# A change to a kernel

A Trainium2 kernel in raw Bass. Each change is traced through the code before it is run; then its result is given, and at the end why.

## The inputs

From the reference program:

~~~python
kernel_name = 'mk_xattn_ffn_d2_seqx_r8_2d5807'
~~~

The reference program's inputs, by name, type and shape:

~~~text
x: float32 [32, 128, 128]
ctx_1024: float32 [32, 128, 128]
L0_xattn_Wq: float32 [128, 128]
L0_xattn_Wk: float32 [128, 128]
L0_xattn_Wv: float32 [128, 128]
L0_xattn_Wo: float32 [128, 128]
L0_ffn_Wg: float32 [128, 8]
L0_ffn_bg: float32 [8]
L0_ffn_W1: float32 [8, 128, 256]
L0_ffn_b1: float32 [8, 256]
L0_ffn_W2: float32 [8, 256, 128]
L0_ffn_b2: float32 [8, 128]
L1_xattn_q_w: float32 [128, 128]
L1_xattn_q_b: float32 [128]
L1_xattn_k_w: float32 [128, 128]
L1_xattn_k_b: float32 [128]
L1_xattn_v_w: float32 [128, 128]
L1_xattn_v_b: float32 [128]
L1_xattn_o_w: float32 [128, 128]
L1_xattn_o_b: float32 [128]
L1_ffn_W1: float32 [512, 128]
L1_ffn_b1: float32 [512]
L1_ffn_W2: float32 [128, 512]
L1_ffn_b2: float32 [128]
~~~

## The kernel

This version passes the check below. Parts that the changes do not touch are left out, as marked.

~~~python
from contextlib import ExitStack
import concourse.bass as bass
from concourse import mybir
F32 = mybir.dt.float32
BF16 = mybir.dt.bfloat16
U32 = mybir.dt.uint32
U16 = mybir.dt.uint16
ACT = mybir.ActivationFunctionType
ALU = mybir.AluOpType
AX = mybir.AxisListType
B, S, D = 32, 128, 128
H = 16
DH = D // H
E = 8
HID = 256
NCH = HID // 128
G = 4
NG = B // G
F = 512
FC = F // 128
WINDOW = 64
EPS = 1e-5
QB = 127.0
MAGIC = 1.5 * 2.0 ** 23
SLOT = 64
ROWS = 6 * DH
Q_L, K_L = 4, 3
# ... lines 28 to 66 left out
def build(nc, t, out):
    ctx = ExitStack()
    with ctx:
        def sb(name, shape, dt=F32):
            return ctx.enter_context(nc.sbuf_tensor(name, shape, dt))
        def ps(name, shape, dt=F32):
            return ctx.enter_context(nc.psum_tensor(name, shape, dt))
        def sem(name):
            return ctx.enter_context(nc.semaphore(name))
        X = sb("X", [128, B, D])
        ctxT = sb("ctxT", [128, B, S])
        ident = sb("ident", [128, 128])
        identb = sb("identb", [128, 128], BF16)
        rope_c = [sb(f"rope_c{i}", [128, 2, DH]) for i in range(2)]
        rope_s = [sb(f"rope_s{i}", [128, 2, DH]) for i in range(2)]
        pick = sb("pick", [128, H, 128], BF16)
        mask = sb("mask", [128, 2, 128], BF16)
        iota = sb("iota", [128, E])
        ones = sb("ones", [1, 128])
        wq = [sb(f"wq{i}", [128, D]) for i in range(2)]
        wkv = [sb(f"wkv{i}", [128, 2 * D]) for i in range(2)]
        wo = [sb(f"wo{i}", [128, D]) for i in range(2)]
        qkvb = sb("qkvb", [1, 3 * D])
        ob = sb("ob", [1, D])
        wg = sb("wg", [128, E])
        bg = sb("bg", [1, E])
        w1 = sb("w1", [128, E, HID])
        b1 = sb("b1", [128, E, NCH])
        w2 = sb("w2", [128, E, NCH, D])
        b2 = sb("b2", [E, D])
# ... lines 97 to 122 left out
        QT = [sb(f"QT{i}", [128, H // 2, 128], BF16) for i in range(2)]
        KT = [sb(f"KT{i}", [128, H // 2, 128], BF16) for i in range(2)]
        V = [sb(f"V{i}", [128, H, 32]) for i in range(4)]
# ... lines 126 to 128 left out
        PT = [sb(f"PT{i}", [128, H // 2, 128]) for i in range(2)]
# ... lines 130 to 132 left out
        onT = sb("onT", [128, 128])
        xg = sb("xg", [128, G, D])
        xgT = [sb(f"xgT{i}", [128, G, 128]) for i in range(2)]
        logit = sb("logit", [128, G, E])
        top = sb("top", [128, G, 8])
        topi = sb("topi", [128, G, 8], U32)
        topf = sb("topf", [128, G, 8])
# ... lines 140 to 148 left out
        combT = [sb(f"combT{i}", [E, G, 128]) for i in range(2)]
        hid = [[sb(f"hid{i}{c}", [128, G, 128]) for c in range(NCH)] for i in range(2)]
# ... lines 151 to 166 left out
        M = [ps(f"M{i}", [128, 512]) for i in range(4)]
        Mb = [m[:, :].bitcast(BF16) for m in M]
        loaded_first = sem("loaded_first")
        loaded_x = sem("loaded_x")
        loaded = sem("loaded")
        consts_pool = sem("consts_pool")
        wabs_ready = sem("wabs_ready")
        wsum_ps = sem("wsum_ps")
        wstep = sem("wstep")
        w_ternary = sem("w_ternary")
        out_done = [sem(f"out_done{i}") for i in range(2)]
        LOADS_FIRST, LOADS_X, LOADS = 16 * 9, 16 * 3, 16 * 20
        stats_ready = [sem(f"stats_ready{i}") for i in range(4)]
        ln_step = [sem(f"ln_step{i}") for i in range(4)]
        ln_ready = [sem(f"ln_ready{i}") for i in range(4)]
        LN_STEPS = 7
        CONSTS = 13
        WARM_UP = 16
        layers = [AttentionEvents(sem, L) for L in range(2)]
        m_xg = sem("m_xg")
        m_xgT_ps = sem("m_xgT_ps")
        m_xgT_sb = sem("m_xgT_sb")
        m_logit_ps = sem("m_logit_ps")
        m_logit_sb = sem("m_logit_sb")
        m_top = sem("m_top")
        m_carry = sem("m_carry")
# ... lines 193 to 201 left out
        m_y_added = sem("m_y_added")
        GATE_STEPS = 9
# ... lines 204 to 223 left out
        def after(eng, s, v):
            if not isinstance(v, int) or v > 0:
                eng.wait_ge(s, v)
        def one(tensor, n):
            return tensor[:, bass.ds(n, 1)].rearrange("p a b -> p (a b)")
        def pipeline(eng, L, step):
            FIRST, LAST, LOOP0, TURNS = -5, B, 3, (5, 6)[L]
            def peeled(n):
                step(n, n % 4, lambda k: 0 <= n + k < B)
            for n in range(FIRST, LOOP0):
                peeled(n)
            if eng is nc.tensor:
                keep_warm(layers[L])
            with eng.Fori(LOOP0, LOOP0 + 4 * (TURNS - 1) + 1, 4) as n:
                for i in range(4):
                    step(n + i, (LOOP0 + i) % 4, lambda k: True)
            for n in range(LOOP0 + 4 * TURNS, LAST + 1):
                peeled(n)
# ... lines 242 to 258 left out
        def _(sp):
            def load(counter, *pairs):
                for dst, src in pairs:
                    sp.dma_start(dst, src).then_inc(counter, 16)
            load(loaded_first, (X[:, 0:4, :], t["x"][:, 0:4, :]), (ident[:, :], t["c_ident"]),
                 (ctxT[:, 0:4, :], t["ctxT"][:, 0:4, :]), (wq[0][:, :], t["wq0"]), (wkv[0][:, :], t["wkv0"]),
                 (rope_c[0][:, :, :], t["c_rope_c0"]), (rope_s[0][:, :, :], t["c_rope_s0"]),
                 (identb[:, :].bitcast(U16), t["c_identb"]), (pick[:, :, :].bitcast(U16), t["c_pick"]))
            load(loaded_x, (X[:, 4:, :], t["x"][:, 4:, :]), (ctxT[:, 4:, :], t["ctxT"][:, 4:, :]),
                 (wo[0][:, :], t["wo0"]))
            load(loaded, (mask[:, 0, :].bitcast(U16), t["c_mask_qk"]), (mask[:, 1, :].bitcast(U16), t["c_mask_kq"]),
                 (rope_c[1][:, :, :], t["c_rope_c1"]), (rope_s[1][:, :, :], t["c_rope_s1"]),
                 (iota[:, :], t["c_iota"]), (wq[1][:, :], t["wq1"]), (wkv[1][:, :], t["wkv1"]),
                 (wo[1][:, :], t["wo1"]), (qkvb[:, :], t["qkvb"]), (ob[:, :], t["ob"]), (wg[:, :], t["wg"]),
                 (bg[:, :], t["bg"]), (w1[:, :, :], t["w1"]), (b1[:, :, :], t["b1"]), (w2[:, :, :, :], t["w2"]),
                 (b2[:, :], t["b2"]), (fw1[:, :], t["fw1"]), (fw2[:, :, :], t["fw2"]),
                 (fb1[:, :], t["fb1"].broadcast_to([128, F])), (fb2[:, :], t["fb2"].broadcast_to([128, D])))
            with sp.Fori(0, B - 1, 2) as n:
                for p in range(2):
                    sp.wait_ge(f_out, n + (p + 1))
                    sp.dma_start(out[:, bass.ds(n + p, 1), :].rearrange("p a b -> p (a b)"),
                                 yout[p][:, :]).then_inc(out_done[p], 16)
            for p in range(2):
                sp.wait_ge(out_done[p], 16 * (B // 2))
        @block.gpsimd
        def _(pool):
            pool.memset(minus_half[:, :], -0.5).then_inc(consts_pool, 1)
            pool.memset(half[:, :], 0.5).then_inc(consts_pool, 1)
            for i in range(2):
                pool.memset(stack[i][:, :, :], 0.0).then_inc(consts_pool, 1)
            for i in range(4):
                pool.memset(V[i][:, :, :], 1.0).then_inc(consts_pool, 1)
            pool.memset(msplit[:, :], 0.0).then_inc(consts_pool, 1)
            pool.memset(ones[:, :], 1.0).then_inc(consts_pool, 1)
            pool.memset(onesq[:, :], 1.0).then_inc(consts_pool, 1)
            pool.memset(absmax[:, :, :], 1.0).then_inc(consts_pool, 1)
            pool.memset(magic[:, :], MAGIC).then_inc(consts_pool, 1)
            pool.wait_ge(consts_pool, CONSTS)
            pool.wait_ge(loaded, LOADS)
            def moments(k, j):
                base = j * LN_STEPS
                at = bass.ds(j * 2, 2)
                pool.wait_ge(stats_ready[k], j * 2 + 2)
                after(pool, ln_ready[k], j * 2)
                if k > 1 and isinstance(j, int) and j == 0:
                    pool.wait_ge(ln_ready[k - 2], B)
                ln_m, ln_d, ln_q, ln_d2, ln_q2, ln_d3, ln_v = ln_tmp[k % 2]
                pool.tensor_tensor(ln_m[:, :], stats[:, at, 1], stats[:, at, 4], ALU.add).then_inc(ln_step[k], 1)
                pool.tensor_tensor(ln_d[:, :], stats[:, at, 1], stats[:, at, 4], ALU.subtract).then_inc(ln_step[k], 1)
                pool.tensor_tensor(ln_q[:, :], stats[:, at, 2], stats[:, at, 5], ALU.add).then_inc(ln_step[k], 1)
                pool.wait_ge(ln_step[k], base + 3)
                pool.tensor_tensor(mean[:, at], ln_m[:, :], half[:, 0:2], ALU.mult).then_inc(ln_ready[k], 1)
                pool.tensor_scalar(ln_d2[:, :], ln_d[:, :], 0.5, None, ALU.mult).then_inc(ln_step[k], 1)
                pool.tensor_scalar(ln_q2[:, :], ln_q[:, :], 1.0 / D, EPS, ALU.mult, ALU.add).then_inc(ln_step[k], 1)
                pool.wait_ge(ln_step[k], base + 5)
                pool.tensor_tensor(ln_d3[:, :], ln_d2[:, :], ln_d2[:, :], ALU.mult).then_inc(ln_step[k], 1)
                pool.wait_ge(ln_step[k], base + 6)
                pool.tensor_tensor(ln_v[:, :], ln_d3[:, :], ln_q2[:, :], ALU.add).then_inc(ln_step[k], 1)
                pool.wait_ge(ln_step[k], base + 7)
                pool.tensor_tensor(rstd[:, at], ln_v[:, :], minus_half[:, 0:2], ALU.pow).then_inc(ln_ready[k], 1)
            def context(a, n, p):
                after(pool, a.proj_ps, n - 1)
                pool.tensor_copy(ctx_now[p][:, :], one(ctxT, n)).then_inc(a.ctx_ready, 1)
            def contexts(a, n):
                context(a, n, 0)
                context(a, n + 1, 1)
            a = layers[0]
            pool.wait_ge(loaded_first, LOADS_FIRST)
            contexts(a, 0)
            moments(0, 0)
            moments(0, 1)
            contexts(a, 2)
            pool.wait_ge(loaded_x, LOADS_X)
            moments(0, 2)
            contexts(a, 4)
            moments(0, 3)
            contexts(a, 6)
            moments(0, 4)
            moments(1, 0)
            with pool.Fori(1, B // 2 - 4) as j:
                moments(0, j + 4)
                contexts(a, j * 2 + 6)
                moments(1, j)
# ... lines 342 to 368 left out
        def _(pe):
            def turn_xn(a, k, p):
                pe.wait_ge(a.xn_ready, k + 1)
                after(pe, a.v_copied, k)
                pe.transpose(M[0][:, 0:128], xn[p % 2][:, :], ident[:, :]).then_inc(a.xnT_ps, 1)
            def project(a, L, k, p):
                pe.wait_ge(a.ctx_ready, k + 1)
                pe.wait_ge(a.xnT_sb, k + 1)
                if L == 1:
                    pe.matmul(M[0][:, 128:512], ones[0:1, :], qkvb[0:1, :], start=True, stop=False,
                              skip_group_check=True)
                pe.matmul(M[0][:, 128:256], xnT[p % 2][:, :], wq[L][:, :], start=(L == 0), stop=True,
                          skip_group_check=True)
                pe.matmul(M[0][:, 256:512], ctx_now[p % 2][:, :], wkv[L][:, :], start=(L == 0), stop=True,
                          skip_group_check=True).then_inc(a.proj_ps, 1)
            def turn_q(a, k, p):
                pe.wait_ge(a.l_ready, k + 1)
                after(pe, a.kT_sb, k)
                for j in range(H // 2):
                    mm = pe.transpose(Mb[1][:, j * 128:(j + 1) * 128],
                                      stack[p % 2][:, 2 * j:2 * j + 2, :].rearrange("p a b -> p (a b)"),
                                      identb[:, :])
                mm.then_inc(a.qT_ps, 1)
            def turn_k(a, k, p):
                pe.wait_ge(a.qT_sb, k + 1)
# ... lines 394 to 416 left out
            def turn_max(a, k):
                pe.wait_ge(a.ms_ready, k + 1)
                after(pe, a.oT_sb, k)
                pe.transpose(Mb[2][:, 0:128], msplit[:, :], identb[:, :]).then_inc(a.mT_ps, 1)
            def scores_turned(a, L, k, p, u):
                pe.wait_ge((a.max0, a.max1)[u], k + 1)
                if u == 0:
                    pe.wait_ge(a.mT_sb, k + 1)
                masked(L, 1, pairs[u])
                for i in range(4):
                    for b in range(2):
                        r, j = 64 * b, 4 * u + i
                        pe.matmul(pairs[u][:, b, i, :], KT[p % 2][r:r + ROWS, j, :], QT[p % 2][r:r + ROWS, j, :],
                                  start=(L == 0), stop=False, skip_group_check=True)
                        mm = pe.matmul(pairs[u][:, b, i, :], pick[r:r + 64, 2 * j + b, :], mT[r:r + 64, :],
                                       start=False, stop=True, skip_group_check=True)
                mm.then_inc((a.st0_ps, a.st1_ps)[u], 1)
            def weighted(a, k, p, u):
# ... lines 435 to 444 left out
                if u == 1:
                    mm.then_inc(a.pv1, 1)
            def turn_o(a, k):
                pe.wait_ge(a.oT_sb, k + 1)
                after(pe, a.x_done, k)
                for j in range(4):
                    mm = pe.transpose(M[3][:, j * 128:(j + 1) * 128], oT[:, j, :], ident[:, :])
                mm.then_inc(a.o_ps, 1)
            def turn_on(a, k):
                pe.wait_ge(a.on_ready, k + 1)
                pe.transpose(M[3][:, 0:128], on[:, :], ident[:, :]).then_inc(a.onT_ps, 1)
            def project_out(a, L, k):
                pe.wait_ge(a.onT_sb, k + 1)
                if L == 1:
                    pe.matmul(M[3][:, 128:256], ones[0:1, :], ob[0:1, :], start=True, stop=False,
                              skip_group_check=True)
                pe.matmul(M[3][:, 128:256], onT[:, :], wo[L][:, :], start=(L == 0), stop=True,
                          skip_group_check=True).then_inc(a.y_ps, 1)
            def attention(L):
                a = layers[L]
                def step(n, p, there):
                    if there(0):
                        scores_turned(a, L, n, p, 0)
                        scores_turned(a, L, n, p, 1)
                    if there(2):
                        turn_q(a, n + 2, p + 2)
                    if there(1):
                        scores(a, L, n + 1, p + 1, 0)
                    if there(4):
                        turn_xn(a, n + 4, p + 4)
                    if there(-1):
                        turn_on(a, n - 1)
                    if there(0):
                        weighted(a, n, p, 0)
                    if there(1):
                        scores(a, L, n + 1, p + 1, 1)
                    if there(0):
                        weighted(a, n, p, 1)
                    if there(2):
                        turn_k(a, n + 2, p + 2)
                    if there(-1):
                        project_out(a, L, n - 1)
                    if there(4):
                        project(a, L, n + 4, p + 4)
                    if there(1):
                        turn_max(a, n + 1)
                    if there(0):
                        turn_o(a, n)
                if L == 0:
                    pe.wait_ge(loaded_x, LOADS_X)
                pipeline(pe, L, step)
            def moe_front(g, p):
                pe.wait_ge(m_xg, (g + 1) * G)
                after(pe, m_xgT_sb, g)
                for b in range(G):
                    mm = pe.transpose(M[0][:, b * 128:(b + 1) * 128], xg[:, b, :], ident[:, :])
                mm.then_inc(m_xgT_ps, 1)
                pe.wait_ge(m_xgT_sb, g + 1)
                after(pe, m_combT_sb, g)
                for b in range(G):
                    pe.matmul(M[1][:, b * E:(b + 1) * E], ones[0:1, :], bg[0:1, :], start=True, stop=False,
                              skip_group_check=True)
                    mm = pe.matmul(M[1][:, b * E:(b + 1) * E], xgT[p][:, b, :], wg[:, :], start=False, stop=True,
                                   skip_group_check=True)
                mm.then_inc(m_logit_ps, 1)
            def moe_comb(g, p):
                pe.wait_ge(m_comb, g + 1)
                for b in range(G):
                    mm = pe.transpose(M[1][0:E, b * 128:(b + 1) * 128], comb[p][:, b, :], ident[:, :])
                mm.then_inc(m_combT_ps, 1)
            def moe_hidden(g, p, e):
                for c in range(NCH):
                    k = e * NCH + c
                    bank = pairs[e % 2][:, c, :, :]
                    after(pe, m_h_sb, g * (E * NCH) + (k - 2 * NCH + 1))
                    pe.matmul(bank, w1[:, e, c * 128:(c + 1) * 128], xgT[p][:, :, :], start=True,
                              stop=True).then_inc(m_h_ps, 1)
            def moe_out(g, e):
                j = e + 1
                after(pe, m_y_added, g * ((E + 1) * G) + (j - 1) * G)
                pe.wait_ge(m_h_sb, g * (E * NCH) + (e + 1) * NCH)
                for b in range(G):
                    for c in range(NCH):
                        mm = pe.matmul(M[2 + j % 2][:, b * 128:(b + 1) * 128], hid[e % 2][c][:, b, :],
                                       w2[:, e, c, :], start=(c == 0), stop=(c == NCH - 1), skip_group_check=True)
                mm.then_inc(m_y_ps, 1)
            def moe_bias(g, p):
                pe.wait_ge(m_combT_sb, g + 1)
                after(pe, m_y_added, g * ((E + 1) * G))
                for b in range(G):
                    mm = pe.matmul(M[2][:, b * 128:(b + 1) * 128], combT[p][:, b, :], b2[:, :], start=True,
                                   stop=True, skip_group_check=True)
                mm.then_inc(m_y_ps, 1)
            def moe():
                def step(g, p, front=True):
                    moe_bias(g, p)
                    moe_hidden(g, p, 0)
                    for e in range(1, E):
                        moe_hidden(g, p, e)
                        moe_out(g, e - 1)
                        if front and e == 2:
                            moe_front(g + 1, 1 - p)
                        if front and e == 5:
                            moe_comb(g + 1, 1 - p)
                    moe_out(g, E - 1)
                moe_front(0, 0)
                moe_comb(0, 0)
                step(0, 0)
                pe.wait_ge(wabs_ready, 2)
                pe.wait_ge(m_combT_sb, 2)
                pe.matmul(M[1][:, 0:2], onesq[:, :], wsum[:, :], start=True, stop=True).then_inc(wsum_ps, 1)
                pe.wait_ge(wstep, 1)
                with pe.Fori(1, NG - 2, 2) as g:
                    step(g, 1)
                    step(g + 1, 0)
                step(NG - 1, 1, front=False)
# ... lines 561 to 567 left out
            def ffn_down(n):
# ... lines 569 to 575 left out
                for c in range(FC):
                    mm = pe.matmul(M[3][:, 0:128], hqT[:, c, :], fw2q[:, c, :], start=(c == 0), stop=(c == FC - 1))
                mm.then_inc(f_y_ps, 1)
            def ffn():
                def step(n, p, there):
                    if there(-1):
                        ffn_down(n - 1)
                    if there(2):
                        ffn_up(n + 2)
                ffn_pipeline(pe, step)
            pe.wait_ge(loaded_first, LOADS_FIRST)
            pe.wait_ge(consts_pool, CONSTS)
            attention(0)
            pe.wait_ge(loaded, LOADS)
            moe()
            attention(1)
            pe.wait_ge(w_ternary, 2)
            ffn()
        @block.scalar
        def _(act):
# ... lines 596 to 630 left out
            def attention(L):
                a = layers[L]
                def step(n, p, there):
                    if there(3):
                        v_out(a, n + 3, p + 3)
                    if there(0):
                        exps(a, n, 0)
                        exps(a, n, 1)
                    if there(2):
                        qT_out(a, n + 2, p + 2)
                    if there(3):
                        high_parts(a, n + 3, p + 3)
                    if there(4):
                        xnT_out(a, n + 4, p + 4)
                    if there(-1):
                        onT_out(a, n - 1)
                    if there(0):
                        oT_out(a, n)
                    if there(2):
                        kT_out(a, n + 2, p + 2)
                pipeline(act, L, step)
            def moe_front(g, p):
                act.wait_ge(m_xgT_ps, g + 1)
                act.copy(xgT[p][:, :, :], M[0][:, :].rearrange("p (b q) -> p b q", b=G)).then_inc(m_xgT_sb, 1)
            def moe_gate(g):
                act.wait_ge(m_gate, g * GATE_STEPS + 1)
                act.activation(egap[:, :], gap[:, :], ACT.Exp).then_inc(m_egap, 1)
            def moe_combT(g, p):
                act.wait_ge(m_combT_ps, g + 1)
                act.copy(combT[p][:, :, :], M[1][0:E, :].rearrange("p (b q) -> p b q", b=G)).then_inc(m_combT_sb, 1)
            def moe_relu(g, e):
                for c in range(NCH):
                    act.wait_ge(m_h_ps, g * (E * NCH) + (e * NCH + c + 1))
                    after(act, m_y_ps, g * (E + 1) + e)
                    act.activation(hid[e % 2][c][:, :, :], pairs[e % 2][:, c, :, :], ACT.Relu,
                                   bias=b1[:, e, c:c + 1]).then_inc(m_h_sb, 1)
            def moe():
                def step(g, p, front=True):
                    moe_relu(g, 0)
                    for e in range(1, E):
                        moe_relu(g, e)
                        if front and e == 2:
                            moe_front(g + 1, 1 - p)
                            moe_gate(g + 1)
                        if front and e == 5:
                            moe_combT(g + 1, 1 - p)
                moe_front(0, 0)
                moe_gate(0)
                moe_combT(0, 0)
                step(0, 0)
                with act.Fori(1, NG - 2, 2) as g:
                    step(g, 1)
                    step(g + 1, 0)
                step(NG - 1, 1, front=False)
# ... lines 685 to 699 left out
            def ffn():
                def step(n, p, there):
                    if there(-1):
                        ffn_turned_h(n - 1)
                    if there(1):
                        ffn_gelu(n + 1, 1 - p)
                    if there(0):
                        ffn_round(n, p)
                    if there(2):
                        ffn_turned_x(n + 2)
                ffn_pipeline(act, step)
# ... lines 711 to 717 left out
        def _(dve):
# ... lines 719 to 781 left out
            O = M[3][:, :].rearrange("p (h d) -> p h d", h=H)
# ... lines 783 to 793 left out
            def first_stats(k):
                dve.bn_stats(one(stats, k), one(X, k)).then_inc(stats_ready[0], 1)
            def next_stats(a, ln, k):
                dve.wait_ge(a.x_done, k + 1)
                dve.bn_stats(one(stats, k), one(X, k)).then_inc(stats_ready[ln], 1)
            def attention(L):
                a = layers[L]
                def step(n, p, there):
                    if there(2):
                        rest(a, n + 2, p + 2)
                    if there(3):
                        rotate(a, L, n + 3)
                    if there(2):
                        middle_parts(a, n + 2, p + 2)
                    if there(-1):
                        denominators(a, n - 1)
                    if there(2):
                        low_parts(a, n + 2, p + 2)
                    if there(3):
                        rotated(a, n + 3)
                    if there(-1):
                        divide(a, n - 1)
                    if there(1):
                        maxima(a, n + 1, 0)
                        maxima(a, n + 1, 1)
                        max_high(a, n + 1)
                    if there(5):
                        normalise(a, L, n + 5, p + 5)
                    if there(1):
                        max_low(a, n + 1)
                    if there(-1):
                        residual(a, n - 1)
                    if there(1):
                        mT_out(a, n + 1)
                    if there(-1):
                        next_stats(a, 2 * L + 1, n - 1)
                    if L == 0 and there(9):
                        if isinstance(n, int) and n == -5:
                            dve.wait_ge(loaded_x, LOADS_X)
                        first_stats(n + 9)
                pipeline(dve, L, step)
            def moe_front(g, p):
                dve.wait_ge(ln_ready[1], g * G + G)
                after(dve, m_xgT_ps, g)
                for b in range(G):
                    normalised(xg[:, b, :], g * G + b).then_inc(m_xg, 1)
            def moe_gate(g, p):
                base = g * GATE_STEPS
                k = [0]
                def step(ins):
                    k[0] += 1
                    ins.then_inc(m_gate, 1)
                dve.wait_ge(m_logit_ps, g + 1)
                dve.tensor_copy(logit[:, :, :], M[1][:, 0:G * E].rearrange("p (b e) -> p b e", b=G)
                                ).then_inc(m_logit_sb, 1)
                dve.wait_ge(m_logit_sb, g + 1)
                after(dve, m_carry, 2 * g)
                dve.memset(carry[:, 0:1], 0.0).then_inc(m_carry, 1)
                for b in range(G):
                    dve.max(top[:, b, :], logit[:, b, :]).then_inc(m_top, 1)
                dve.wait_ge(m_top, (g + 1) * G)
                after(dve, m_carry, 2 * g)
                dve.memset(carry[:, 1:2], 0.0).then_inc(m_carry, 1)
                for b in range(G):
                    dve.max_index(topi[:, b, :], top[:, b, :], logit[:, b, :]).then_inc(m_topi, 1)
                after(dve, m_egap, g)
                step(dve.tensor_tensor(gap[:, :], top[:, :, 1], top[:, :, 0], ALU.subtract))
                dve.wait_ge(m_topi, (g + 1) * G)
                step(dve.tensor_copy(topf[:, :, :], topi[:, :, :]))
                dve.wait_ge(m_egap, g + 1)
                step(dve.tensor_scalar(egap1[:, :], egap[:, :], 1.0, None, ALU.add))
                dve.wait_ge(m_gate, base + 3)
                step(dve.reciprocal(w_first[:, :], egap1[:, :]))
                wide = iota[:, :].unsqueeze(1).broadcast_to([128, G, E])
                step(dve.tensor_tensor(pick1[:, :, :], wide, topf[:, :, 0:1].broadcast_to([128, G, E]), ALU.is_equal))
                step(dve.tensor_tensor(pick2[:, :, :], wide, topf[:, :, 1:2].broadcast_to([128, G, E]), ALU.is_equal))
                dve.wait_ge(m_gate, base + 6)
                step(dve.tensor_tensor(w_second[:, :], egap[:, :], w_first[:, :], ALU.mult))
                step(dve.tensor_tensor(pick1[:, :, :], pick1[:, :, :],
                                       w_first[:, :].unsqueeze(2).broadcast_to([128, G, E]), ALU.mult))
                dve.wait_ge(m_gate, base + 8)
                step(dve.tensor_tensor(pick2[:, :, :], pick2[:, :, :],
                                       w_second[:, :].unsqueeze(2).broadcast_to([128, G, E]), ALU.mult))
                assert k[0] == GATE_STEPS
                dve.wait_ge(m_gate, base + 9)
                dve.tensor_tensor(comb[p][:, :, :], pick1[:, :, :], pick2[:, :, :], ALU.add).then_inc(m_comb, 1)
            def moe_add(g, p, j):
                base = g * ((E + 1) * G)
                dve.wait_ge(m_y_ps, g * (E + 1) + (j + 1))
                for b in range(G):
                    after(dve, m_y_added, base + ((j - 1) * G + b + 1) if j > 0 else 0)
                    if j > 0:
                        dve.wait_ge(m_comb, g + 1)
                    Y = M[2 + j % 2][:, b * 128:(b + 1) * 128]
                    x = one(X, g * G + b)
                    if j == 0:
                        dve.tensor_tensor(x, Y, x, ALU.add).then_inc(m_y_added, 1)
                    else:
                        dve.scalar_tensor_tensor(x, Y, comb[p][:, b, j - 1:j], x, ALU.mult,
                                                 ALU.add).then_inc(m_y_added, 1)
            def moe_stats(g):
                dve.wait_ge(m_y_added, (g + 1) * ((E + 1) * G))
                for b in range(G):
                    dve.bn_stats(one(stats, g * G + b), one(X, g * G + b)).then_inc(stats_ready[2], 1)
            def moe():
                def step(g, p, front=True):
                    moe_add(g, p, 0)
                    for e in range(1, E):
                        moe_add(g, p, e)
                        if front and e == 1:
                            moe_front(g + 1, 1 - p)
                        if front and e == 2:
                            moe_gate(g + 1, 1 - p)
                    moe_add(g, p, E)
                    moe_stats(g)
                moe_front(0, 0)
                moe_gate(0, 0)
                step(0, 0)
                ternary_weights()
                with dve.Fori(1, NG - 2, 2) as g:
                    step(g, 1)
                    step(g + 1, 0)
                step(NG - 1, 1, front=False)
# ... lines 917 to 920 left out
            def ffn_x_max(n, p):
                dve.wait_ge(f_xn, n + 1)
                dve.tensor_reduce(absmax[:, p, 0:1], fxn[:, :], AX.X, ALU.max,
                                  apply_absolute_value=True).then_inc(f_x_max, 1)
            def ffn_h_max(n, p):
                dve.wait_ge(f_gelu, n + 1)
                dve.tensor_reduce(absmax[:, p, 1:2], hact[p][:, :], AX.X, ALU.max,
                                  apply_absolute_value=True).then_inc(f_h_max, 1)
            def ffn_scales(n, p, there, between):
                if there(2):
                    dve.wait_ge(f_x_max, n + 3)
                if there(0):
                    dve.wait_ge(f_h_max, n + 1)
                dve.tensor_scalar(unit[:, p, :], absmax[:, p, :], EPS, 1.0 / QB, ALU.max, ALU.mult).then_inc(f_unit, 1)
                between()
                dve.wait_ge(f_unit, n + 3)
                dve.reciprocal(inverse[:, p, :], unit[:, p, :]).then_inc(f_inverse, 1)
                dve.tensor_tensor(outscale[:, p, :], unit[:, p, :], wscale[:, :], ALU.mult).then_inc(f_outscale, 1)
            def ffn_round_x(n, p):
                dve.wait_ge(f_inverse, n + 1)
                dve.tensor_scalar(fxr[:, :], fxn[:, :], inverse[:, p, 0:1], MAGIC, ALU.mult, ALU.add).then_inc(f_xr, 1)
                dve.wait_ge(f_xr, n + 1)
                after(dve, f_xqT_ps, n)
                dve.tensor_scalar(fxq[:, :], fxr[:, :], MAGIC, QB, ALU.subtract, ALU.min).then_inc(f_xq, 1)
            def ffn_hidden(n, p):
                dve.wait_ge(f_h_ps, n + 1)
                dve.wait_ge(f_outscale, n + 1)
                after(dve, f_gelu, n - 1)
                dve.scalar_tensor_tensor(hpre[p][:, :], M[1][:, :], outscale[:, p, 0:1], fb1[:, :], ALU.mult,
                                         ALU.add).then_inc(f_hpre, 1)
            def ffn_round_h(n):
                dve.wait_ge(f_hr, n + 1)
                after(dve, f_hqT_ps, n)
                dve.tensor_scalar(hq[:, :], hround[:, :], MAGIC, QB, ALU.subtract, ALU.min).then_inc(f_hq, 1)
            def ffn_out(n, p):
                dve.wait_ge(f_y_ps, n + 1)
                dve.wait_ge(f_xb, n + 1)
                dve.wait_ge(f_outscale, n + 3)
                after(dve, out_done[p], (n - p) * 8)
                dve.scalar_tensor_tensor(yout[p][:, :], M[3][:, 0:128], outscale[:, p, 1:2], xb[:, :], ALU.mult,
                                         ALU.add).then_inc(f_out, 1)
            def ffn():
                def step(n, p, there):
                    q = 1 - p
                    def previous_out():
                        if there(-1):
                            ffn_out(n - 1, q)
                    if there(-1):
                        ffn_round_h(n - 1)
                    if there(2):
                        ffn_normalise(n + 2, p)
                    if there(0):
                        ffn_h_max(n, p)
                    if there(2):
                        ffn_x_max(n + 2, p)
                    if there(1):
                        ffn_hidden(n + 1, q)
                    if there(0) or there(2):
                        ffn_scales(n, p, there, previous_out)
                    else:
                        previous_out()
                    if there(2):
                        ffn_round_x(n + 2, p)
                ffn_pipeline(dve, step)
            def ternary_weights():
                for i, w in enumerate((fw1[:, :], fw2[:, :, :].rearrange("p c d -> p (c d)"))):
                    dve.tensor_reduce(wsum[:, i:i + 1], w, AX.X, ALU.add, apply_absolute_value=True).then_inc(wabs_ready, 1)
                dve.wait_ge(wsum_ps, 1)
                dve.tensor_scalar(wscale[:, :], M[1][:, 0:2], 1.0 / (D * F), EPS, ALU.mult, ALU.max).then_inc(wstep, 1)
                dve.wait_ge(wstep, 1)
                dve.reciprocal(wrecip[:, :], wscale[:, :]).then_inc(wstep, 1)
                dve.wait_ge(wstep, 2)
                for i, (w, wqt) in enumerate(((fw1[:, :], fw1q[:, :]),
                                              (fw2[:, :, :].rearrange("p c d -> p (c d)"),
                                               fw2q[:, :, :].rearrange("p c d -> p (c d)")))):
                    dve.tensor_scalar(w, w, wrecip[:, i:i + 1], MAGIC, ALU.mult, ALU.add).then_inc(wstep, 1)
                    dve.wait_ge(wstep, 3 + 2 * i)
                    dve.tensor_scalar(wtmp[:, :], w, MAGIC, 1.0, ALU.subtract, ALU.min).then_inc(wstep, 1)
                    dve.wait_ge(wstep, 4 + 2 * i)
                    last = dve.tensor_scalar(wqt, wtmp[:, :], -1.0, None, ALU.max)
                    last.then_inc(w_ternary, 1)
                    dve.wait_ge(w_ternary, 1 + i)
# ... lines 1003 to 1011 left out
def constants():
# ... lines 1013 to 1026 left out
    pick = np.zeros((2, 64, H, 128), np.float32)
# ... lines 1028 to 1036 left out
    out["c_iota"] = np.tile(np.arange(E, dtype=np.float32), (128, 1))
    return out
def kernel(**inputs):
# ... lines 1040 to 1045 left out
    arrays = {
# ... lines 1047 to 1051 left out
        "wq1": a["L1_xattn_q_w"].T,
        "wkv1": np.concatenate([a["L1_xattn_k_w"].T, a["L1_xattn_v_w"].T], 1),
        "wo1": a["L1_xattn_o_w"].T,
        "qkvb": np.concatenate([a["L1_xattn_q_b"], a["L1_xattn_k_b"], a["L1_xattn_v_b"]])[None],
        "ob": a["L1_xattn_o_b"][None],
        "wg": a["L0_ffn_Wg"],
        "bg": a["L0_ffn_bg"][None],
        "w1": a["L0_ffn_W1"].transpose(1, 0, 2),
        "b1": a["L0_ffn_b1"].reshape(E, NCH, 128).transpose(2, 0, 1),
        "w2": a["L0_ffn_W2"].reshape(E, NCH, 128, D).transpose(2, 0, 1, 3),
# ... lines 1062 to 1070 left out
    t = {k: nc.dram_tensor(f"in_{k}", v.shape, mb.dt.from_np(v.dtype), kind="ExternalInput").ap()
         for k, v in arrays.items()}
    out = nc.dram_tensor("out_x", (S, B, D), mb.dt.float32, kind="ExternalOutput").ap()
# ... lines 1074 to 1077 left out
~~~

## The check

Each version is built for the chip and then run in the instruction-level simulator with its race detector on. The run must end, and the outputs must be finite and agree with the reference within bounds. A version can fail by a data race, a semaphore race, a deadlock, NaN or inf, wrong values, a read of memory that it has not written, or a refusal by the build. The simulator fills memory that was never written with NaN and refuses most reads of bytes that still belong to an earlier tile.

## Change 1, to the kernel above

~~~diff
--- before.py
+++ after.py
@@ -82,14 +82,16 @@
         pick = sb("pick", [128, H, 128], BF16)
         mask = sb("mask", [128, 2, 128], BF16)
         iota = sb("iota", [128, E])
-        ones = sb("ones", [1, 128])
         wq = [sb(f"wq{i}", [128, D]) for i in range(2)]
         wkv = [sb(f"wkv{i}", [128, 2 * D]) for i in range(2)]
         wo = [sb(f"wo{i}", [128, D]) for i in range(2)]
-        qkvb = sb("qkvb", [1, 3 * D])
-        ob = sb("ob", [1, D])
+        biases = sb("biases", [1, 4 * D])
+        bias_rest = sb("bias_rest", [1, 2, 4 * D])
+        bias_parts = sb("bias_parts", [1, 3, 4 * D], BF16)
+        bias3 = sb("bias3", [3, 4 * D], BF16)
+        ones3 = sb("ones3", [3, 128], BF16)
         wg = sb("wg", [128, E])
-        bg = sb("bg", [1, E])
+        bg = sb("bg", [E, 1])
         w1 = sb("w1", [128, E, HID])
         b1 = sb("b1", [128, E, NCH])
         w2 = sb("w2", [128, E, NCH, D])
@@ -133,6 +135,7 @@
         onT = sb("onT", [128, 128])
         xg = sb("xg", [128, G, D])
         xgT = [sb(f"xgT{i}", [128, G, 128]) for i in range(2)]
+        lT = sb("lT", [E, G, 128])
         logit = sb("logit", [128, G, E])
         top = sb("top", [128, G, 8])
         topi = sb("topi", [128, G, 8], U32)
@@ -170,12 +173,15 @@
         loaded_x = sem("loaded_x")
         loaded = sem("loaded")
         consts_pool = sem("consts_pool")
+        bias_step = sem("bias_step")
+        bias3_ready = sem("bias3_ready")
         wabs_ready = sem("wabs_ready")
         wsum_ps = sem("wsum_ps")
         wstep = sem("wstep")
         w_ternary = sem("w_ternary")
         out_done = [sem(f"out_done{i}") for i in range(2)]
-        LOADS_FIRST, LOADS_X, LOADS = 16 * 9, 16 * 3, 16 * 20
+        LOADS_FIRST, LOADS_X, LOADS = 16 * 8, 16 * 4, 16 * 18
+        AHEAD = 8
         stats_ready = [sem(f"stats_ready{i}") for i in range(4)]
         ln_step = [sem(f"ln_step{i}") for i in range(4)]
         ln_ready = [sem(f"ln_ready{i}") for i in range(4)]
@@ -186,6 +192,8 @@
         m_xg = sem("m_xg")
         m_xgT_ps = sem("m_xgT_ps")
         m_xgT_sb = sem("m_xgT_sb")
+        m_lT_ps = sem("m_lT_ps")
+        m_lT_sb = sem("m_lT_sb")
         m_logit_ps = sem("m_logit_ps")
         m_logit_sb = sem("m_logit_sb")
         m_top = sem("m_top")
@@ -260,19 +268,22 @@
             def load(counter, *pairs):
                 for dst, src in pairs:
                     sp.dma_start(dst, src).then_inc(counter, 16)
-            load(loaded_first, (X[:, 0:4, :], t["x"][:, 0:4, :]), (ident[:, :], t["c_ident"]),
-                 (ctxT[:, 0:4, :], t["ctxT"][:, 0:4, :]), (wq[0][:, :], t["wq0"]), (wkv[0][:, :], t["wkv0"]),
+            load(loaded_first, (X[:, 0:AHEAD, :], t["x"][:, 0:AHEAD, :]), (ident[:, :], t["c_ident"]),
+                 (ctxT[:, 0:AHEAD, :], t["ctxT"][:, 0:AHEAD, :]), (wq[0][:, :], t["wq0"]), (wkv[0][:, :], t["wkv0"]),
                  (rope_c[0][:, :, :], t["c_rope_c0"]), (rope_s[0][:, :, :], t["c_rope_s0"]),
-                 (identb[:, :].bitcast(U16), t["c_identb"]), (pick[:, :, :].bitcast(U16), t["c_pick"]))
-            load(loaded_x, (X[:, 4:, :], t["x"][:, 4:, :]), (ctxT[:, 4:, :], t["ctxT"][:, 4:, :]),
-                 (wo[0][:, :], t["wo0"]))
+                 (identb[:, :].bitcast(U16), t["c_identb"]))
+            load(loaded_x, (pick[:, :, :].bitcast(U16), t["c_pick"]), (X[:, AHEAD:, :], t["x"][:, AHEAD:, :]),
+                 (ctxT[:, AHEAD:, :], t["ctxT"][:, AHEAD:, :]), (wo[0][:, :], t["wo0"]))
             load(loaded, (mask[:, 0, :].bitcast(U16), t["c_mask_qk"]), (mask[:, 1, :].bitcast(U16), t["c_mask_kq"]),
                  (rope_c[1][:, :, :], t["c_rope_c1"]), (rope_s[1][:, :, :], t["c_rope_s1"]),
                  (iota[:, :], t["c_iota"]), (wq[1][:, :], t["wq1"]), (wkv[1][:, :], t["wkv1"]),
-                 (wo[1][:, :], t["wo1"]), (qkvb[:, :], t["qkvb"]), (ob[:, :], t["ob"]), (wg[:, :], t["wg"]),
+                 (wo[1][:, :], t["wo1"]), (biases[:, :], t["biases"]), (wg[:, :], t["wg"]),
                  (bg[:, :], t["bg"]), (w1[:, :, :], t["w1"]), (b1[:, :, :], t["b1"]), (w2[:, :, :, :], t["w2"]),
                  (b2[:, :], t["b2"]), (fw1[:, :], t["fw1"]), (fw2[:, :, :], t["fw2"]),
                  (fb1[:, :], t["fb1"].broadcast_to([128, F])), (fb2[:, :], t["fb2"].broadcast_to([128, D])))
+            sp.wait_ge(bias_step, 5)
+            for i in range(3):
+                sp.dma_start(bias3[i:i + 1, :], bias_parts[0:1, i, :]).then_inc(bias3_ready, 16)
             with sp.Fori(0, B - 1, 2) as n:
                 for p in range(2):
                     sp.wait_ge(f_out, n + (p + 1))
@@ -289,12 +300,11 @@
             for i in range(4):
                 pool.memset(V[i][:, :, :], 1.0).then_inc(consts_pool, 1)
             pool.memset(msplit[:, :], 0.0).then_inc(consts_pool, 1)
-            pool.memset(ones[:, :], 1.0).then_inc(consts_pool, 1)
+            pool.memset(ones3[:, :], 1.0).then_inc(consts_pool, 1)
             pool.memset(onesq[:, :], 1.0).then_inc(consts_pool, 1)
             pool.memset(absmax[:, :, :], 1.0).then_inc(consts_pool, 1)
             pool.memset(magic[:, :], MAGIC).then_inc(consts_pool, 1)
             pool.wait_ge(consts_pool, CONSTS)
-            pool.wait_ge(loaded, LOADS)
             def moments(k, j):
                 base = j * LN_STEPS
                 at = bass.ds(j * 2, 2)
@@ -328,13 +338,13 @@
             moments(0, 0)
             moments(0, 1)
             contexts(a, 2)
-            pool.wait_ge(loaded_x, LOADS_X)
             moments(0, 2)
             contexts(a, 4)
             moments(0, 3)
             contexts(a, 6)
             moments(0, 4)
             moments(1, 0)
+            pool.wait_ge(loaded_x, LOADS_X)
             with pool.Fori(1, B // 2 - 4) as j:
                 moments(0, j + 4)
                 contexts(a, j * 2 + 6)
@@ -375,7 +385,7 @@
                 pe.wait_ge(a.ctx_ready, k + 1)
                 pe.wait_ge(a.xnT_sb, k + 1)
                 if L == 1:
-                    pe.matmul(M[0][:, 128:512], ones[0:1, :], qkvb[0:1, :], start=True, stop=False,
+                    pe.matmul(M[0][:, 128:512], ones3[:, :], bias3[:, 0:3 * D], start=True, stop=False,
                               skip_group_check=True)
                 pe.matmul(M[0][:, 128:256], xnT[p % 2][:, :], wq[L][:, :], start=(L == 0), stop=True,
                           skip_group_check=True)
@@ -456,13 +466,15 @@
             def project_out(a, L, k):
                 pe.wait_ge(a.onT_sb, k + 1)
                 if L == 1:
-                    pe.matmul(M[3][:, 128:256], ones[0:1, :], ob[0:1, :], start=True, stop=False,
+                    pe.matmul(M[3][:, 128:256], ones3[:, :], bias3[:, 3 * D:], start=True, stop=False,
                               skip_group_check=True)
                 pe.matmul(M[3][:, 128:256], onT[:, :], wo[L][:, :], start=(L == 0), stop=True,
                           skip_group_check=True).then_inc(a.y_ps, 1)
             def attention(L):
                 a = layers[L]
                 def step(n, p, there):
+                    if L == 0 and isinstance(n, int) and n == 0:
+                        pe.wait_ge(loaded_x, LOADS_X)
                     if there(0):
                         scores_turned(a, L, n, p, 0)
                         scores_turned(a, L, n, p, 1)
@@ -490,21 +502,21 @@
                         turn_max(a, n + 1)
                     if there(0):
                         turn_o(a, n)
-                if L == 0:
-                    pe.wait_ge(loaded_x, LOADS_X)
                 pipeline(pe, L, step)
-            def moe_front(g, p):
+            def moe_turn_x(g):
                 pe.wait_ge(m_xg, (g + 1) * G)
-                after(pe, m_xgT_sb, g)
+                after(pe, m_lT_sb, g)
                 for b in range(G):
                     mm = pe.transpose(M[0][:, b * 128:(b + 1) * 128], xg[:, b, :], ident[:, :])
                 mm.then_inc(m_xgT_ps, 1)
+            def moe_logits(g, p):
                 pe.wait_ge(m_xgT_sb, g + 1)
+                pe.matmul(M[0][0:E, :], wg[:, :], xgT[p][:, :, :], start=True, stop=True).then_inc(m_lT_ps, 1)
+            def moe_turn_logits(g):
+                pe.wait_ge(m_lT_sb, g + 1)
                 after(pe, m_combT_sb, g)
                 for b in range(G):
-                    pe.matmul(M[1][:, b * E:(b + 1) * E], ones[0:1, :], bg[0:1, :], start=True, stop=False,
-                              skip_group_check=True)
-                    mm = pe.matmul(M[1][:, b * E:(b + 1) * E], xgT[p][:, b, :], wg[:, :], start=False, stop=True,
+                    mm = pe.matmul(M[1][:, b * E:(b + 1) * E], lT[:, b, :], ident[0:E, 0:E], start=True, stop=True,
                                    skip_group_check=True)
                 mm.then_inc(m_logit_ps, 1)
             def moe_comb(g, p):
@@ -519,35 +531,41 @@
                     after(pe, m_h_sb, g * (E * NCH) + (k - 2 * NCH + 1))
                     pe.matmul(bank, w1[:, e, c * 128:(c + 1) * 128], xgT[p][:, :, :], start=True,
                               stop=True).then_inc(m_h_ps, 1)
-            def moe_out(g, e):
+            def moe_out(g, p, e):
                 j = e + 1
                 after(pe, m_y_added, g * ((E + 1) * G) + (j - 1) * G)
                 pe.wait_ge(m_h_sb, g * (E * NCH) + (e + 1) * NCH)
                 for b in range(G):
                     for c in range(NCH):
-                        mm = pe.matmul(M[2 + j % 2][:, b * 128:(b + 1) * 128], hid[e % 2][c][:, b, :],
+                        mm = pe.matmul(M[2 + (j + p) % 2][:, b * 128:(b + 1) * 128], hid[e % 2][c][:, b, :],
                                        w2[:, e, c, :], start=(c == 0), stop=(c == NCH - 1), skip_group_check=True)
                 mm.then_inc(m_y_ps, 1)
             def moe_bias(g, p):
                 pe.wait_ge(m_combT_sb, g + 1)
-                after(pe, m_y_added, g * ((E + 1) * G))
+                after(pe, m_y_added, g * ((E + 1) * G) - G)
                 for b in range(G):
-                    mm = pe.matmul(M[2][:, b * 128:(b + 1) * 128], combT[p][:, b, :], b2[:, :], start=True,
+                    mm = pe.matmul(M[2 + p][:, b * 128:(b + 1) * 128], combT[p][:, b, :], b2[:, :], start=True,
                                    stop=True, skip_group_check=True)
                 mm.then_inc(m_y_ps, 1)
             def moe():
                 def step(g, p, front=True):
+                    moe_hidden(g, p, 0)
                     moe_bias(g, p)
-                    moe_hidden(g, p, 0)
                     for e in range(1, E):
                         moe_hidden(g, p, e)
-                        moe_out(g, e - 1)
+                        moe_out(g, p, e - 1)
                         if front and e == 2:
-                            moe_front(g + 1, 1 - p)
-                        if front and e == 5:
+                            moe_turn_x(g + 1)
+                        if front and e == 3:
+                            moe_logits(g + 1, 1 - p)
+                        if front and e == 4:
+                            moe_turn_logits(g + 1)
+                        if front and e == 6:
                             moe_comb(g + 1, 1 - p)
-                    moe_out(g, E - 1)
-                moe_front(0, 0)
+                    moe_out(g, p, E - 1)
+                moe_turn_x(0)
+                moe_logits(0, 0)
+                moe_turn_logits(0)
                 moe_comb(0, 0)
                 step(0, 0)
                 pe.wait_ge(wabs_ready, 2)
@@ -588,6 +606,7 @@
             attention(0)
             pe.wait_ge(loaded, LOADS)
             moe()
+            pe.wait_ge(bias3_ready, 16 * 3)
             attention(1)
             pe.wait_ge(w_ternary, 2)
             ffn()
@@ -652,6 +671,10 @@
             def moe_front(g, p):
                 act.wait_ge(m_xgT_ps, g + 1)
                 act.copy(xgT[p][:, :, :], M[0][:, :].rearrange("p (b q) -> p b q", b=G)).then_inc(m_xgT_sb, 1)
+            def moe_logits(g):
+                act.wait_ge(m_lT_ps, g + 1)
+                act.activation(lT[:, :, :], M[0][0:E, :].rearrange("p (b q) -> p b q", b=G), ACT.Identity,
+                               bias=bg[:, 0:1]).then_inc(m_lT_sb, 1)
             def moe_gate(g):
                 act.wait_ge(m_gate, g * GATE_STEPS + 1)
                 act.activation(egap[:, :], gap[:, :], ACT.Exp).then_inc(m_egap, 1)
@@ -671,10 +694,14 @@
                         moe_relu(g, e)
                         if front and e == 2:
                             moe_front(g + 1, 1 - p)
+                        if front and e == 3:
+                            moe_logits(g + 1)
+                        if front and e == 4:
                             moe_gate(g + 1)
-                        if front and e == 5:
+                        if front and e == 6:
                             moe_combT(g + 1, 1 - p)
                 moe_front(0, 0)
+                moe_logits(0)
                 moe_gate(0)
                 moe_combT(0, 0)
                 step(0, 0)
@@ -828,7 +855,7 @@
                     if there(-1):
                         next_stats(a, 2 * L + 1, n - 1)
                     if L == 0 and there(9):
-                        if isinstance(n, int) and n == -5:
+                        if isinstance(n, int) and n + 9 == AHEAD:
                             dve.wait_ge(loaded_x, LOADS_X)
                         first_stats(n + 9)
                 pipeline(dve, L, step)
@@ -884,7 +911,7 @@
                     after(dve, m_y_added, base + ((j - 1) * G + b + 1) if j > 0 else 0)
                     if j > 0:
                         dve.wait_ge(m_comb, g + 1)
-                    Y = M[2 + j % 2][:, b * 128:(b + 1) * 128]
+                    Y = M[2 + (j + p) % 2][:, b * 128:(b + 1) * 128]
                     x = one(X, g * G + b)
                     if j == 0:
                         dve.tensor_tensor(x, Y, x, ALU.add).then_inc(m_y_added, 1)
@@ -902,7 +929,7 @@
                         moe_add(g, p, e)
                         if front and e == 1:
                             moe_front(g + 1, 1 - p)
-                        if front and e == 2:
+                        if front and e == 4:
                             moe_gate(g + 1, 1 - p)
                     moe_add(g, p, E)
                     moe_stats(g)
@@ -910,6 +937,7 @@
                 moe_gate(0, 0)
                 step(0, 0)
                 ternary_weights()
+                split_biases()
                 with dve.Fori(1, NG - 2, 2) as g:
                     step(g, 1)
                     step(g + 1, 0)
@@ -962,9 +990,9 @@
             def ffn():
                 def step(n, p, there):
                     q = 1 - p
-                    def previous_out():
-                        if there(-1):
-                            ffn_out(n - 1, q)
+                    def hidden():
+                        if there(1):
+                            ffn_hidden(n + 1, q)
                     if there(-1):
                         ffn_round_h(n - 1)
                     if there(2):
@@ -973,15 +1001,25 @@
                         ffn_h_max(n, p)
                     if there(2):
                         ffn_x_max(n + 2, p)
-                    if there(1):
-                        ffn_hidden(n + 1, q)
                     if there(0) or there(2):
-                        ffn_scales(n, p, there, previous_out)
-                    else:
-                        previous_out()
+                        ffn_scales(n, p, there, hidden)
+                    if there(-1):
+                        ffn_out(n - 1, q)
                     if there(2):
                         ffn_round_x(n + 2, p)
                 ffn_pipeline(dve, step)
+            def split_biases():
+                dve.tensor_copy(bias_parts[:, 0, :], biases[:, :]).then_inc(bias_step, 1)
+                dve.wait_ge(bias_step, 1)
+                dve.tensor_tensor(bias_rest[:, 0, :], biases[:, :], bias_parts[:, 0, :], ALU.subtract
+                                  ).then_inc(bias_step, 1)
+                dve.wait_ge(bias_step, 2)
+                dve.tensor_copy(bias_parts[:, 1, :], bias_rest[:, 0, :]).then_inc(bias_step, 1)
+                dve.wait_ge(bias_step, 3)
+                dve.tensor_tensor(bias_rest[:, 1, :], bias_rest[:, 0, :], bias_parts[:, 1, :], ALU.subtract
+                                  ).then_inc(bias_step, 1)
+                dve.wait_ge(bias_step, 4)
+                dve.tensor_copy(bias_parts[:, 2, :], bias_rest[:, 1, :]).then_inc(bias_step, 1)
             def ternary_weights():
                 for i, w in enumerate((fw1[:, :], fw2[:, :, :].rearrange("p c d -> p (c d)"))):
                     dve.tensor_reduce(wsum[:, i:i + 1], w, AX.X, ALU.add, apply_absolute_value=True).then_inc(wabs_ready, 1)
@@ -1052,10 +1090,9 @@
         "wq1": a["L1_xattn_q_w"].T,
         "wkv1": np.concatenate([a["L1_xattn_k_w"].T, a["L1_xattn_v_w"].T], 1),
         "wo1": a["L1_xattn_o_w"].T,
-        "qkvb": np.concatenate([a["L1_xattn_q_b"], a["L1_xattn_k_b"], a["L1_xattn_v_b"]])[None],
-        "ob": a["L1_xattn_o_b"][None],
+        "biases": np.concatenate([a[f"L1_xattn_{x}_b"] for x in "qkvo"])[None],
         "wg": a["L0_ffn_Wg"],
-        "bg": a["L0_ffn_bg"][None],
+        "bg": a["L0_ffn_bg"][:, None],
         "w1": a["L0_ffn_W1"].transpose(1, 0, 2),
         "b1": a["L0_ffn_b1"].reshape(E, NCH, 128).transpose(2, 0, 1),
         "w2": a["L0_ffn_W2"].reshape(E, NCH, 128, D).transpose(2, 0, 1, 3),
~~~

### Trace

1. Inventory, in the diff's order.
 - Buffers: `ones`, `qkvb` and `ob` go. `biases`, `bias_rest`, `bias_parts`, `bias3` and `ones3` come. `bg` becomes [E, 1], and `lT` [8, 4, 128] is added.
 - Semaphores: `bias_step`, `bias3_ready`, `m_lT_ps` and `m_lT_sb` are added.
 - Constants: `LOADS_FIRST, LOADS_X, LOADS = 16 * 8, 16 * 4, 16 * 18`, and `AHEAD = 8`.
 - SP: the load lists are regrouped, and three small SBUF-to-SBUF DMAs follow a wait on `bias_step`.
 - Pool: memset of `ones3`; the `loaded` wait is removed; the `loaded_x` wait moves down.
 - PE: layer 1 biases come through K=3 matmuls. The `loaded_x` wait moves to n == 0. The gate front splits into three parts using M[0] and M[1]. The output banks of the experts become `2 + (j + p) % 2`. A `bias3_ready` wait is added.
 - ACT: `moe_logits` is added, and the slots move.
 - DVE: the wait at `AHEAD`, the bank parity, the gate at e == 4, `split_biases`, and a new order in the ffn step.
 - Host arrays: `biases` and the transposed `bg`.

2. Are the three load totals exact? Each pair gives one DMA with `.then_inc(counter, 16)`.
 - `loaded_first`: X, ident, ctxT, wq0, wkv0, rope_c0, rope_s0, identb. That is 8, and the constant is 16 * 8 = 128. Exact.
 - `loaded_x`: pick, X, ctxT, wo0. That is 4, and 64 agrees.
 - `loaded`: mask qk and kq (2), rope_c1 and rope_s1 (4), iota, wq1, wkv1 (7), wo1, biases, wg (10), bg, w1, b1, w2 (14), b2, fw1, fw2 (17), fb1, fb2 (19). That is 19 DMAs, or 304. The constant is 288.

3. The count is checked against the old list: the same entries with `qkvb` and `ob` in place of `biases` come to 20, and the old constant was 16 * 20. Two entries left and one came, so 19 is right and 18 is one short. No other line moves an entry out of this list, since `pick` moved from `loaded_first` to `loaded_x`.

4. What does the short count do? `pe.wait_ge(loaded, LOADS)` before `moe()` asks for 288 of 304. All 19 DMAs are issued by SP with no wait between them. The Trainium skill's DMA page states that completion is not FIFO per issuing engine, and that when DMAs in flight share a semaphore, later DMAs' engine completions can fill an earlier one's count. So 288 can be reached by any 18 whole DMAs, or by parts of all 19. The wait is therefore met by different increments and orders no particular load before its readers: `wg`, `w1`, `b2`, `wq[1]`, `wkv[1]`. No printed second wait raises this to 304. The waits on `loaded` in ACT and DVE, if any, are in omitted lines, but they would use the same constant.

5. Does an exact wait elsewhere cover PE? Pool's `pool.wait_ge(loaded, LOADS)` is removed, and it carried the same name in any case. In practice the loads land long before attention(0) ends, so the values would likely be right. The happens-before relation is still missing, which is what a race detector judges.

6. Bias splitting. `split_biases` makes five increments, each dependent op preceded by its wait (1, 2, 3, 4). SP waits for 5, then three DMAs give 48, and PE waits for `16 * 3`. That count is exact. `ones3` is among Pool's 13 memsets (2 + 2 + 4 + msplit, ones3, onesq, absmax, magic), matching CONSTS = 13. Operands `ones3` and `bias3` are both bf16 on partitions 0-2, so the matmul is well formed.

7. Early loads. Contexts 0..7 use ctxT below AHEAD. The first `contexts(a, 8)`, at j = 1, comes after Pool's new `loaded_x` wait. DVE reaches `first_stats(8)` at n = -1, where n + 9 == 8 takes the wait. On PE, `pick` is read in `scores_turned` at n = 0, after the wait, and `wo[0]` at n = 1. Whether `scores` or `keep_warm` read `pick` earlier is in left-out lines.

8. Gate front. `moe_turn_x(g)` writes M[0] after m_lT_sb >= g. `moe_logits` overwrites M[0][0:E] after ACT's copy (m_xgT_sb >= g + 1). ACT's `lT` rewrite at g + 1 follows a PE matmul issued after turn_logits(g), and the skill says matmuls complete in program order. `moe_turn_logits` waits for m_combT_sb >= g before M[1], and `moe_comb` waits for m_comb, which follows DVE's read of the logits. These close.

9. Could the moved slots deadlock? DVE's gate at e = 4 comes after moe_add(4), which needs m_y_ps = 5, so PE's moe_out(3). PE issues that before `moe_turn_logits` at e == 4. moe_comb at e == 6 follows moe_out for j = 6, which needs adds j = 0..4, all issued before the gate. ACT's gate follows relu(4), and PE's earlier steps need no later relu. No cycle appears.

10. Output banks. For g, p the bias uses M[2+p]. The previous group (parity 1-p) last used that bank at j = 7, since 7 + 1 - p has parity p. `g * 36 - 4` is exactly the count after j = 7's adds. For j = 1 the wait g * 36 covers the previous j = 8 in the other bank. DVE's `Y` uses the same formula. Correct.

11. Ffn order. At turn n, hidden(n+1) needs f_outscale >= n + 2, which scales of turn n-1 supply, with `outscale[q]`. ffn_out(n-1) needs n + 2 as well. f_unit reaches n + 3 inside turn n. At n = B only out runs, outside the scales branch. At n = -2 hidden is absent. Consistent on the printed lines.

12. Weighing. The one fault is certain in the code on every schedule: a threshold of 288 against 304 unordered DMA increments. It is met at the first wait on `loaded`, ahead of any read of the affected buffers, so a semaphore report should come before a data race on, say, `fb2` or `w1`. A detector that assumes SP queue order would instead report a data race on the last load. The forecast is a semaphore race.

Verdict before the run: it fails with a semaphore race (chance of passing: 5 in 100).

### Result

The version failed with a semaphore race.

~~~text
SemaphoreRace: Activation (I-5423) waits for semaphore $102 loaded >= 288, which can be met by SP (I-64) (incremented it to 16), SP (I-65) (incremented it to 32), SP (I-66) (incremented it to 48), SP (I-67) (incremented it to 64), SP (I-68) (incremented it to 80), SP (I-69) (incremented it to 96), SP (I-70) (incremented it to 112), SP (I-71) (incremented it to 128), SP (I-72) (incremented it to 144), SP (I-73) (incremented it to 160), SP (I-74) (incremented it to 176), SP (I-75) (incremented it to 192), SP (I-76) (incremented it to 208), SP (I-77) (incremented it to 224), SP (I-78) (incremented it to 240), SP (I-79) (incremented it to 256), SP (I-80) (incremented it to 272), SP (I-81) (incremented it to 288) and also by SP (I-65) (incremented it to 32), SP (I-66) (incremented it to 48), SP (I-67) (incremented it to 64), SP (I-68) (incremented it to 80), SP (I-69) (incremented it to 96), 
~~~

## Trying a fix

Steps 2 to 4 already found this fault: 19 DMAs give `loaded` 304, while `LOADS` is 288. The message shows it at Activation (I-5423), whose wait for 288 can be met by SP (I-64) to (I-81) or by a set that starts at (I-65); its end is cut. The constant must be `16 * 19`.

~~~diff
--- before.py
+++ after.py
@@ -181,5 +181,5 @@
         w_ternary = sem("w_ternary")
         out_done = [sem(f"out_done{i}") for i in range(2)]
-        LOADS_FIRST, LOADS_X, LOADS = 16 * 8, 16 * 4, 16 * 18
+        LOADS_FIRST, LOADS_X, LOADS = 16 * 8, 16 * 4, 16 * 19
         AHEAD = 8
         stats_ready = [sem(f"stats_ready{i}") for i in range(4)]
~~~

With 304 every increment of the 19 DMAs is needed, so each wait on `loaded` has a single way to be met and orders all the loads. The other two totals, 128 and 64, match their lists. The remaining risk is a second fault that the first hid: the removed Pool wait on `loaded`, the later `loaded_x` wait on PE with `pick` behind it, or the new ffn order. The printed lines support all three. Chance of passing: 77 in 100.

The patched version passed the check.

The run confirms that `16 * 19` cures the fault: the wait now needs the full 304 that the list gives. It adds no order beyond that and gives up no part of the change. The run does not test any other hunk alone, and the patched version was not run on a chip. No other printed place needs mending, since `LOADS_FIRST` and `LOADS_X` match their lists. The try's "The printed lines support all three" goes too far: `scores`, `keep_warm`, part of Pool's code and `ffn_pipeline` are left out, so for those parts only the pass in the simulator speaks.

## Why change 1 failed

The deciding rule is on the Trainium skill's DMA page: completion is not FIFO per issuing engine, and DMAs in flight on one semaphore can fill each other's count. The kernel before the change was protected by its exact 320, which only all 20 loads together reach.

On a chip the short wait could release a reader before one load has landed, so the hazard is real by that rule. The long first attention layer would likely hide it (not run).

The trace in hindsight. The forecast was right, and by the real cause. Steps 2 to 4 decided it, and they hold. One detail of step 11 is false and does not bear on the result: at n = B `ffn_round_h(n - 1)` runs as well as `ffn_out(n - 1)`, since both stand under `there(-1)`. Step 4 quoted the PE wait; the run met the Activation wait first, and that line is left out, as the step allowed. Step 5's "values would likely be right" is a timing guess that no run shows. Step 7 leaves `scores` and `keep_warm` open, and step 11 rests on the unseen `ffn_pipeline`. The pass of the patched version, which differs only in the constant, settles those doubts for the simulator: gate front, banks and ffn order all stand there unchanged.

To carry over. When a change adds, removes or merges entries in a list of DMAs that share one semaphore, recount the entries against the threshold. Where the increments that the wait does not count are ordered neither after the wait nor after the counted increments, a threshold below the full total lets more than one subset of the DMAs release the wait.
